# Pool engine's program in the attention block: the walk over the 32 head groups and the hand-over to the expert phase

A Trainium2 kernel in raw Bass, reviewed for correctness before it was run.

## The reference

~~~python
import numpy as np
import jax
import jax.numpy as jnp
def _softmax(x, axis=-1):
    return jax.nn.softmax(x, axis=axis)
def _gelu(x):
    return jax.nn.gelu(x, approximate=True)
def _silu(x):
    return jax.nn.silu(x)
def _sigmoid(x):
    return jax.nn.sigmoid(x)
def _layernorm(x, axis=-1, eps=1e-05):
    m = jnp.mean(x, axis=axis, keepdims=True)
    v = jnp.var(x, axis=axis, keepdims=True)
    return (x - m) / jnp.sqrt(v + eps)
def _scatter_add(tgt, idx, src, axis=0):
    return tgt.at[idx].add(src)
def _segment_sum(src, seg, n):
    return jax.ops.segment_sum(src, seg, n)
kernel_name = 'mk_flamingo_gated_d1_seqx_r4_4d35fd'
def setup_inputs(seed: int=0):
    np.random.seed(seed)
    _w = jnp.asarray
    def _rec_inputs():
        import jax
        import jax.numpy as jnp
        _rk = jax.random.key(seed)
        x = 7.22e-05 + 1 * jax.random.normal(jax.random.fold_in(_rk, 1), (16, 128, 512), jnp.float32)
        _lenS = 128 - jax.random.randint(jax.random.fold_in(_rk, 7), (16,), 0, max(1, 128 // 4) + 1, jnp.int32)
        _lenS2 = 128 - jax.random.randint(jax.random.fold_in(_rk, 8), (16,), 0, max(1, 128 // 4) + 1, jnp.int32)
        _ctx_2048P = jax.random.normal(jax.random.fold_in(_rk, 11), (16, 16, 512), jnp.float32)
        _ctx_2048c = jax.random.dirichlet(jax.random.fold_in(_rk, 511), 0.3 * jnp.ones((16,), jnp.float32), (16, 128))
        _ctx_2048t = jnp.einsum('bsk,bkd->bsd', _ctx_2048c, _ctx_2048P)
        _ctx_2048t = _ctx_2048t * jax.lax.rsqrt(jnp.mean(jnp.square(_ctx_2048t)) + 1e-12) * 0.953939
        ctx_2048 = 4.13588e-05 + 0.999923 * (_ctx_2048t + 0.3 * jax.random.normal(jax.random.fold_in(_rk, 611), (16, 128, 512), jnp.float32))
        _g = jax.random.normal(jax.random.fold_in(_rk, 9001), (2, 1), jnp.float32)
        _g = jnp.sign(_g) * jnp.maximum(jnp.abs(_g), 1.0) + (_g == 0) * 1.0
        g_xattn = _g[0]
        g_ffn = _g[1]
        return (x, ctx_2048, g_xattn, g_ffn)
    x, ctx_2048, g_xattn, g_ffn = _rec_inputs()
    def _L0_xattn_setup():
        import jax, jax.numpy as jnp
        import numpy as np
        N_HEAD = 8
        key = jax.random.key(seed)
        k1, k2, k3 = jax.random.split(key, 3)
        b, d, m = (4, 256, 512)
        c, n = (256, 512)
        q = jax.random.normal(k1, (b, d, m), dtype=jnp.float32)
        k = jax.random.normal(k2, (d // d * b, d, n), dtype=jnp.float32).reshape(b, d, n)
        v = jax.random.normal(k3, (b, c, n), dtype=jnp.float32)
        return {'q': q, 'k': k, 'v': v}
    _L0_xattn_all = _L0_xattn_setup()
    _L0_xattn_in = {k: v for k, v in _L0_xattn_all.items() if k in ()}
    del _L0_xattn_all
    def _L0_ffn_setup():
        import jax, jax.numpy as jnp
        import numpy as np
        B, S, H = (2, 256, 512)
        E, F = (16, 256)
        TOP_K = 4
        SH_F = 1408
        key = jax.random.key(seed)
        ks = jax.random.split(key, 9)
        sc = 0.02
        return {'hidden_states': jax.random.normal(ks[0], (B, S, H), dtype=jnp.float32), 'w_router': jax.random.normal(ks[1], (H, E), dtype=jnp.float32) * sc, 'w_gate': jax.random.normal(ks[2], (E, H, F), dtype=jnp.float32) * sc, 'w_up': jax.random.normal(ks[3], (E, H, F), dtype=jnp.float32) * sc, 'w_down': jax.random.normal(ks[4], (E, F, H), dtype=jnp.float32) * sc, 'w_sh_gate': jax.random.normal(ks[5], (H, SH_F), dtype=jnp.float32) * sc, 'w_sh_up': jax.random.normal(ks[6], (H, SH_F), dtype=jnp.float32) * sc, 'w_sh_down': jax.random.normal(ks[7], (SH_F, H), dtype=jnp.float32) * sc, 'w_sh_expert_gate': jax.random.normal(ks[8], (H, 1), dtype=jnp.float32) * sc}
    _L0_ffn_all = _L0_ffn_setup()
    _L0_ffn_in = {k: v for k, v in _L0_ffn_all.items() if k in ('w_router', 'w_gate', 'w_up', 'w_down', 'w_sh_gate', 'w_sh_up', 'w_sh_down', 'w_sh_expert_gate')}
    del _L0_ffn_all
    return {'x': x, 'ctx_2048': ctx_2048, 'g_xattn': g_xattn, 'g_ffn': g_ffn, 'L0_ffn_w_router': _L0_ffn_in['w_router'], 'L0_ffn_w_gate': _L0_ffn_in['w_gate'], 'L0_ffn_w_up': _L0_ffn_in['w_up'], 'L0_ffn_w_down': _L0_ffn_in['w_down'], 'L0_ffn_w_sh_gate': _L0_ffn_in['w_sh_gate'], 'L0_ffn_w_sh_up': _L0_ffn_in['w_sh_up'], 'L0_ffn_w_sh_down': _L0_ffn_in['w_sh_down'], 'L0_ffn_w_sh_expert_gate': _L0_ffn_in['w_sh_expert_gate']}
def reference(x, ctx_2048, g_xattn, g_ffn, L0_ffn_w_router, L0_ffn_w_gate, L0_ffn_w_up, L0_ffn_w_down, L0_ffn_w_sh_gate, L0_ffn_w_sh_up, L0_ffn_w_sh_down, L0_ffn_w_sh_expert_gate):
    import jax
    import jax.numpy as jnp
    def _L0_xattn_ref(q, k, v):
        import jax, jax.numpy as jnp
        import numpy as np
        N_HEAD = 8
        b, d, m = q.shape
        c = v.shape[1]
        h = N_HEAD
        qh = q.reshape(b * h, d // h, m)
        kh = k.reshape(b * h, d // h, -1)
        vh = v.reshape(b * h, c // h, -1)
        scale = 1.0 / jnp.sqrt(jnp.asarray(d // h, dtype=q.dtype))
        qk = jnp.einsum('bdm,bdn->bmn', qh, kh) * scale
        sm = jax.nn.softmax(qk, axis=-1)
        ret = jnp.einsum('bmn,bcn->bcm', sm, vh)
        return ret.reshape(b, c, m)
    def _L0_ffn_ref(hidden_states, w_router, w_gate, w_up, w_down, w_sh_gate, w_sh_up, w_sh_down, w_sh_expert_gate):
        import jax, jax.numpy as jnp
        import numpy as np
        B, S, H = (2, 256, 512)
        E, F = (16, 256)
        TOP_K = 4
        SH_F = 1408
        b, s, h = hidden_states.shape
        x = hidden_states.reshape(-1, h)
        router_logits = x @ w_router
        probs = jax.nn.softmax(router_logits, axis=-1)
        topk_w, topk_ids = jax.lax.top_k(probs, TOP_K)
        topk_w = topk_w / jnp.sum(topk_w, axis=-1, keepdims=True)
        combine = jnp.sum(jax.nn.one_hot(topk_ids, E, dtype=x.dtype) * topk_w[..., None], axis=1)
        g = jnp.einsum('th,ehf->tef', x, w_gate)
        u = jnp.einsum('th,ehf->tef', x, w_up)
        act = jax.nn.silu(g) * u
        act = act * combine[:, :, None]
        moe_out = jnp.einsum('tef,efh->th', act, w_down)
        sg = jax.nn.silu(x @ w_sh_gate) * (x @ w_sh_up)
        shared = sg @ w_sh_down
        gate = jax.nn.sigmoid(x @ w_sh_expert_gate)
        out = moe_out + gate * shared
        return out.reshape(b, s, h)
    x = x + jnp.tanh(g_xattn[0]) * _L0_xattn_ref(_layernorm(x, axis=-1), ctx_2048, ctx_2048)
    x = x + jnp.tanh(g_ffn[0]) * _L0_ffn_ref(_layernorm(x, axis=-1), L0_ffn_w_router, L0_ffn_w_gate, L0_ffn_w_up, L0_ffn_w_down, L0_ffn_w_sh_gate, L0_ffn_w_sh_up, L0_ffn_w_sh_down, L0_ffn_w_sh_expert_gate)
    return x
_drawn_inputs = setup_inputs
def setup_inputs(seed=0):
    import zlib
    import numpy as np
    out = dict(_drawn_inputs(seed))
    spreads = {}
    factors = {'L0_ffn_w_router': 4.691,
     'L0_ffn_w_gate': 4.178,
     'L0_ffn_w_up': 4.091,
     'L0_ffn_w_down': 4.087,
     'L0_ffn_w_sh_expert_gate': 8.0}
    for name, (base, spread) in spreads.items():
        noise = np.random.default_rng([zlib.crc32(name.encode()), seed]).standard_normal(out[name].shape)
        drawn = base * np.exp(spread * noise) if base else spread * noise
        out[name] = jnp.asarray(drawn.astype(out[name].dtype))
    for name, factor in factors.items():
        out[name] = (out[name] * factor).astype(out[name].dtype)
    return out
~~~

## The kernel before

This version failed with a data race:

~~~text
RaceCondition: Single-core race (core 0)
READ(max_parts1) without proper synchronization with prior op WRITE(max_parts1) which is Pool instruction #277, but this READ is only synchronized with Pool instructions through #275.
Prior Instruction I-999 :  PL TensorCopy out=[dt.float32r@max_parts1_set:[[32, 128], [16, 2], [1, 8]]] in=[dt.float32@maxima1_set:[[16, 128], [1, 16]]]  update:S[mhi_done]++1
Current Instruction I-1001 :  PL TensorTensor wait:S[mhi_done]>=2 out=[dt.float32@max_parts1_set+8:[[32, 128], [16, 2], [1, 8]]] in=[dt.float32@maxima1_set:[[16, 128], [1, 16]], dt.float32@max_parts1_set:[[32, 128], [16, 2], [1, 8]]] op=AluOpType.subtract  update:S[mlo_done]++1
~~~

Parts that the change does not touch are left out, as marked.

~~~python
from contextlib import ExitStack
import concourse.bass as bass
from concourse import mybir
F32 = mybir.dt.float32
F32R = mybir.dt.float32r
U32 = mybir.dt.uint32
I32 = mybir.dt.int32
ALU = mybir.AluOpType
ACT = mybir.ActivationFunctionType
AX_X = mybir.AxisListType.X
P = 128
class Group:
    def __init__(self, q, r):
        self.q, self.r, self.g = q, r, 4 * r + q
    def known(self):
        return isinstance(self.r, int)
    def at_least(self, n):
        return not self.known() or self.g >= n
    def before(self, n):
        return not self.known() or self.g < n
    def earlier(self):
        return Group((self.q - 1) % 4, self.r if self.q else self.r - 1)
class Chunk:
    BEFORE_EXPERTS = 4
# ... lines 25 to 33 left out
    def tile(self, t, f):
        return t if self.tiles == 1 else 2 * self.unit(t) - 4 + f
    def slot(self, t, f):
        return t % 2 if self.tiles == 1 else f
    def last_tile(self):
        return self.tile(self.ex.NT - 1, self.tiles - 1)
# ... lines 40 to 42 left out
class Experts:
    TERMS = ((0, 0), (1, 0), (0, 1))
    PIECE = 1024
# ... lines 46 to 76 left out
    def first_products(self, pe, c, t, f, piece):
        i = c.slot(t, f)
        dst, done = ((self.g_ps, self.g_done), (self.u_ps, self.u_done))[piece]
        n = 0
# ... lines 81 to 87 left out
def gated_block(nc, x, ctx_in, g_xattn, g_ffn, w_router, w_gate, w_up, w_down, ws_gate, ws_up, ws_down, w_eg, out):
    B, TOK, D = x.shape
    NE, _, FE = w_gate.shape
    FS = ws_gate.shape[1]
    HEADS = 8
    HD = TOK // HEADS
    HG = 4
    GR = HG * HD
    NG = B * HEADS // HG
    KC = D // P
    SCALE = float(HD) ** -0.5
    EPS = 1e-5
    ROWS = 3 * HD
    TOP = 4
    NCOL = NE + 1
    assert TOK == P and D == 512 and KC == 4 and HG * 32 == P and NG == 32 and FE == 256 and TOP == KC
    with ExitStack() as whole:
        def sem(name):
            return whole.enter_context(nc.semaphore(name))
        def held(stack, name, shape, dt=F32):
            return stack.enter_context(nc.sbuf_tensor(name, shape, dt))
# ... lines 109 to 121 left out
        score_ps = whole.enter_context(nc.psum_tensor("score_ps", [P, 2, 2, D], F32))
# ... lines 123 to 125 left out
        ps = lambda name, shape, dt=F32: attn.enter_context(nc.psum_tensor(name, shape, dt))
# ... lines 127 to 160 left out
        q_dram, k_dram = (nc.dram_tensor(f"{n}_dram", (B, HEADS, HD, 3, D), F32, kind="Internal").ap() for n in "qk")
        yn_dram = nc.dram_tensor("yn_dram", (B, TOK, D), F32, kind="Internal").ap()
# ... lines 163 to 197 left out
        def prepared(s):
            return s.q % 2 == 0 and s.before(NG - 4)
        def slots(eng, slot):
            for g in range(7):
                slot(Group(g % 4, g // 4))
            with eng.Fori(1, 6) as i:
                for q in (3, 4, 5, 6):
                    slot(Group(q % 4, i + q // 4))
            for g in range(27, NG):
                slot(Group(g % 4, g // 4))
        def fix_rows(eng, i):
            eng.memset(k_stack[i][:, :, :].bitcast(F32), -1.0).then_inc(fixed_rows[i], 1)
        PLACE = {6: 0, 7: 1, 0: 2, 1: 3, 2: 5, 3: 6, 4: 7, 5: 8}
        OUTPUTS, VALUES, LAST = 4, 8, 17
        def pair_of_unit(q, g, u):
            if isinstance(g, int) and g < 2:
                return u % 2
            return (q - (1 if u >= 6 else 2) + PLACE[u]) % 2
        def pair_of_outputs(s):
            return (s.q + OUTPUTS) % 2
        def bank_of_score(e):
            return e % 3 if e < VALUES else (e + 1) % 3
        def units_of(s):
            one, two = ((s.q + n) % 4 for n in (1, 2))
            found = []
            if s.known() and s.g == 0:
                found += [(1, 1, 0, u) for u in (4, 5)]
            if s.before(NG - 1):
                found += [(one, s.g + 1, s.r + (s.q + 1) // 4, u) for u in (6, 7)]
            if s.before(NG - 2):
                found += [(two, s.g + 2, s.r + (s.q + 2) // 4, u) for u in range(6)]
            return found
        def head(j):
            return j % 2, j // 2, 2 * (j % 2) + j // 2
        block = attn.enter_context(nc.Block())
        @block.sync
        def _(sp):
            def load_rows(b, j, waits):
                if waits:
                    sp.wait_ge(xn_done, b - 1)
                    sp.wait_ge(k_lo_done, b - 1)
                sp.dma_start(x_in[j], x[b]).then_inc(x_loaded[j], 16)
                sp.dma_start(k_in[j], ctx_in[b]).then_inc(k_loaded[j], 16)
            def store_halves(b, j):
                for dram, tile, parts, done, stored in ((k_dram, k_hi, slice(0, 3, 2), k_hi_done, k_stored), (k_dram, k_lo, slice(1, 2), k_lo_done, k_stored),
                                                        (q_dram, q_hi, slice(0, 2), q_hi_done, q_stored), (q_dram, q_lo, slice(2, 3), q_lo_done, q_stored)):
                    sp.wait_ge(done, b + 1)
                    dst = dram[b][:, :, parts].rearrange("h e m d -> (h e) m d")
                    src = tile[j][:, :].bitcast(F32).rearrange("p (m d) -> p m d", m=1)
                    sp.dma_start(dst, src.to_broadcast([P, dst.shape[1], D]) if dst.shape[1] > 1 else src).then_inc(stored[j], 16)
            def load_values(j, b, half):
                sp.dma_start(v_rows[j][:, :], ctx_in[b][half * GR:(half + 1) * GR, :]).then_inc(v_loaded[j], 16)
            def load_stack(i, b, half, n):
                for stack, stored, dram in ((k_stack, k_stored, k_dram), (q_stack, q_stored, q_dram)):
                    sp.wait_ge(stored[half_of_pair(i)], 32 * n + 32)
                    for hf in range(2):
                        src = dram[b][half * HG + 2 * hf:half * HG + 2 * hf + 2].rearrange("h e m d -> (e m) h d")
                        sp.dma_start(stack[i][64 * hf:64 * hf + ROWS, :, :].bitcast(F32), src).then_inc(stack_loaded[i], 16)
            def half_of_pair(i):
                return i // 2
            def store_max_rows(i, g):
                sp.wait_ge(mt_done, g + 1)
                for hf in range(2):
                    sp.dma_start(q_stack[i][64 * hf + ROWS:64 * hf + ROWS + 2, :, :].bitcast(F32),
                                 max_t[16 * hf:16 * hf + 16, :].bitcast(F32)).then_inc(max_rows[i], 16)
            for b in range(2):
                load_rows(b, b, False)
            for b in range(2):
                store_halves(b, b)
                for half in range(2):
                    sp.wait_ge(fixed_rows[2 * b + half], 1)
                    load_stack(2 * b + half, b, half, 0)
                if b == 0:
                    load_values(0, 0, 0)
                    load_values(1, 0, 1)
            load_rows(2, 0, True)
            store_max_rows(0, 0)
            def keep_y(b, j):
                sp.wait_ge(yn_done, b + 1)
                sp.dma_start(y_all[:, bass.ds(b * D, D)], x_res[j][:, :]).then_inc(y_kept[j], 16)
                sp.dma_start(yn_dram[b], yn[:, :]).then_inc(yn_stored, 16)
            def slot(s):
                if s.before(NG - 2):
                    sp.wait_ge(vm_done, s.g + 1)
                    load_values(s.q % 2, 2 * s.r + s.q // 2 + 1, s.q % 2)
                if s.q % 2 == 0:
                    b, j = 2 * s.r + s.q // 2, s.q // 2
                    if s.at_least(4):
                        keep_y(b - 2, j)
                        sp.wait_ge(y_kept[j], 16 * s.r)
                    sp.dma_start(x_res[j][:, :], x[b]).then_inc(res_loaded[j], 16)
                if s.before(NG - 1):
                    store_max_rows((s.q + 1) % 4, s.g + 1)
                if prepared(s):
                    store_halves(2 * s.r + 2 + s.q // 2, s.q // 2)
                if s.q % 2 == 1 and s.before(NG - 5):
                    load_rows(2 * s.r + 3 + s.q // 2, (s.q // 2 + 1) % 2, True)
                if s.before(NG - 4):
                    sp.wait_ge(sb_done, 16 * s.g + 16)
                    load_stack(s.q, 2 * s.r + 2 + s.q // 2, s.q % 2, s.r + 1)
            slots(sp, slot)
            sp.wait_ge(sb_done, 16 * (NG - 2))
            ex.load_chunk(sp, first_chunk, ex.w_loaded)
            for j in range(2):
                keep_y(B - 2 + j, j)
            for j in range(2):
                sp.wait_ge(y_kept[j], 16 * (B // 2))
            sp.wait_ge(yn_stored, 16 * B)
        @block.gpsimd
        def _(pool):
            def lower_keys(b, j):
                pool.wait_ge(k_hi_done, b + 1)
                pool.tensor_tensor(k_lo[j][:, :], k_in[j], k_hi[j][:, :].bitcast(F32), ALU.subtract).then_inc(k_lo_done, 1)
            def deviation(b, j):
                pool.wait_ge(mv_done, b + 1)
                pool.tensor_tensor(var_eps[:, :], mean_var[j][:, 1:2], eps[:, :], ALU.add).then_inc(ve_done, 1)
                pool.wait_ge(ve_done, b + 1)
                pool.tensor_tensor(rstd[j][:, :], var_eps[:, :], expo[:, :], ALU.pow).then_inc(rstd_done, 1)
            def prepare(b, j, n):
                pool.wait_ge(k_loaded[j], 16 * n + 16)
                pool.wait_ge(k_stored[j], 32 * n)
                deviation(b, j)
                pool.tensor_copy(k_hi[j][:, :], k_in[j]).then_inc(k_hi_done, 1)
                pool.wait_ge(rstd_done, b + 1)
                lower_keys(b, j)
                pool.tensor_scalar(xn[j][:, :], x_in[j], mean_var[j][:, 0:1], rstd[j][:, 0:1],
                                   ALU.subtract, ALU.mult).then_inc(xn_done, 1)
                pool.wait_ge(xn_done, b + 1)
                pool.wait_ge(q_stored[j], 32 * n)
                pool.sem_inc(pool_waited, 1)
                pool.tensor_copy(q_hi[j][:, :], xn[j][:, :]).then_inc(q_hi_done, 1)
                lower_queries(b, j)
            def lower_queries(b, j):
                pool.wait_ge(q_hi_done, b + 1)
                pool.tensor_tensor(q_lo[j][:, :], xn[j][:, :], q_hi[j][:, :].bitcast(F32), ALU.subtract).then_inc(q_lo_done, 1)
            pool.memset(ident[:, :], 0.0).then_inc(s_const, 1)
            pool.memset(expo[:, :], -0.5).then_inc(s_const, 1)
            pool.memset(eps[:, :], EPS).then_inc(s_const, 1)
            pool.memset(w_r[:, :, :], 0.0).then_inc(s_const, 1)
            fix_rows(pool, 0)
            fix_rows(pool, 1)
            pool.wait_ge(s_const, 4)
            deviation(0, 0)
            lower_keys(0, 0)
            pool.affine_select(out=ident[:, :], in_=ident[:, :], compare_op=ALU.not_equal, fill=1.0,
                               base=0, pattern=[[-1, P]], channel_multiplier=1).then_inc(s_const, 1)
            for j in range(2):
                pool.memset(v_t[j][:, :, :, :], 0.0).then_inc(s_const, 1)
            pool.wait_ge(s_const, 7)
            for j in range(2):
                pool.memset(v_t[j][:, :, :, HD:HD + 1], 1.0).then_inc(s_const, 1)
            deviation(1, 1)
            lower_keys(1, 1)
            fix_rows(pool, 2)
            fix_rows(pool, 3)
            def reciprocal_deviation(b):
                pool.wait_ge(mv2_done, b + 1)
                pool.tensor_tensor(var_eps2[:, :], mean_var2[:, 1:2], eps[:, :], ALU.add).then_inc(ve2_done, 1)
                pool.wait_ge(ve2_done, b + 1)
                pool.tensor_tensor(rstd2[:, :], var_eps2[:, :], expo[:, :], ALU.pow).then_inc(rstd2_done, 1)
            def normed(b, j):
                pool.wait_ge(rstd2_done, b + 1)
                if not (isinstance(b, int) and b == 0):
                    pool.wait_ge(ynt_done, b)
                    pool.wait_ge(yn_stored, 16 * b)
                pool.sem_inc(pool_waited, 1)
                pool.tensor_scalar(yn[:, :], x_res[j][:, :], mean_var2[:, 0:1], rstd2[:, 0:1],
                                   ALU.subtract, ALU.mult).then_inc(yn_done, 1)
            def split_yn(b):
                at = bass.ds(b * TOK, TOK)
                pool.wait_ge(yn32_done, b + 1)
                pool.sem_inc(pool_waited, 1)
                pool.tensor_copy(yn_t[:, 0, :, at], yn32[:, :, :]).then_inc(ynhi_done, 1)
                pool.wait_ge(ynhi_done, b + 1)
                pool.tensor_tensor(yn_t[:, 1, :, at], yn32[:, :, :], yn_t[:, 0, :, at].bitcast(F32),
                                   ALU.subtract).then_inc(ynlo_done, 1)
            def split_maxima(q, g):
                whole_max = maxima[q % 2][:, :].rearrange("p (h u) -> p h u", u=8)
                hi, lo = (max_parts[q % 2][:, :, a, :] for a in range(2))
                pool.wait_ge(max_done, 8 * g + 8)
                if not (isinstance(g, int) and g < 2):
                    pool.wait_ge(vm_done, g - 1)
                pool.sem_inc(pool_waited, 1)
                pool.tensor_copy(hi.bitcast(F32R), whole_max).then_inc(mhi_done, 1)
                pool.wait_ge(mhi_done, g + 1)
                pool.tensor_tensor(lo, whole_max, hi, ALU.subtract).then_inc(mlo_done, 1)
            def residual(b, j, n):
                pool.wait_ge(scaled_done, b + 1)
                pool.wait_ge(res_loaded[j], 16 * n + 16)
                pool.tensor_tensor(x_res[j][:, :], back[:, :], x_res[j][:, :], ALU.add).then_inc(y_done, 1)
            def slot(s):
                if has_late(s):
                    residual(batch_late(s), 1 if s.q == 1 else 0, s.r - 1 if s.q == 1 else s.r)
                if s.q % 2 == 0 and s.at_least(4):
                    split_yn(2 * s.r + s.q // 2 - 2)
                if s.before(NG - 1):
                    split_maxima((s.q + 1) % 4, s.g + 1)
                if prepared(s):
                    prepare(2 * s.r + 2 + s.q // 2, s.q // 2, s.r + 1)
                if has_late(s):
                    reciprocal_deviation(batch_late(s))
                    normed(batch_late(s), 1 if s.q == 1 else 0)
            split_maxima(0, 0)
            slots(pool, slot)
            split_yn(B - 2)
            slots(pool, slot)
            for i in range(3):
                pool.wait_ge(ex.w_hi_done, i + 1)
                pool.tensor_tensor(first_chunk.piece(ex.half(0, 1), i), first_chunk.piece(w_raw, i),
                                   first_chunk.piece(ex.half(0, 0), i).bitcast(F32), ALU.subtract).then_inc(ex.w_lo_done, 1)
            residual(B - 1, 1, B // 2 - 1)
            reciprocal_deviation(B - 1)
            normed(B - 1, 1)
            split_yn(B - 1)
        @block.scalar
        def _(act):
            act.wait_ge(k_loaded[0], 16)
            act.activation(k_hi[0][:, :], k_in[0], ACT.Copy).then_inc(k_hi_done, 1)
            def upper_queries(b, j):
                act.wait_ge(xn_done, b + 1)
                act.activation(q_hi[j][:, :], xn[j][:, :], ACT.Copy).then_inc(q_hi_done, 1)
            upper_queries(0, 0)
            act.wait_ge(k_loaded[1], 16)
            act.activation(k_hi[1][:, :], k_in[1], ACT.Copy).then_inc(k_hi_done, 1)
            upper_queries(1, 1)
            act.wait_ge(s_const, 4)
            act.dma_start(w_r[:, :, 0:NE], w_router.rearrange("(k p) e -> p k e", p=P)).then_inc(s_small, 16)
            act.dma_start(w_r[:, :, NE:NCOL], w_eg.rearrange("(k p) e -> p k e", p=P),
                          allow_slow_non_contiguous=True).then_inc(s_small, 16)
            act.dma_start(g_raw[:, 0:1], g_xattn.partition_broadcast(P)).then_inc(s_small, 16)
            act.dma_start(g_raw[:, 1:2], g_ffn.partition_broadcast(P)).then_inc(s_small, 16)
            act.wait_ge(s_small, 64)
            act.activation(tanh_g[:, :], g_raw[:, :], ACT.Tanh).then_inc(s_tanh, 1)
            def copy_out(g):
                act.wait_ge(pv_done, 4 * g + 4)
                if not (isinstance(g, int) and g == 0):
                    act.wait_ge(ot_done, g)
                act.activation(o_sb[:, :], o_ps[:, :], ACT.Copy).then_inc(o_done, 1)
            def values_and_maxima(q, g, n, bank):
                act.wait_ge(vm_done, g + 1)
                if not (isinstance(g, int) and g == 0):
                    act.wait_ge(max_rows[(q - 1) % 4], 32 * n + 32)
                act.activation(max_t[:, :], sb_ps[0:8 * HG, bank, 256:384], ACT.Copy).then_inc(mt_done, 1)
                if not (isinstance(g, int) and g < 2):
                    act.wait_ge(pv_done, 4 * g - 4)
                act.activation(v_t[q % 2][:, :, :, 0:HD],
                               sb_ps[:, bank, 0:KC * GR].rearrange("p (k h e) -> p k h e", k=KC, h=HG), ACT.Copy).then_inc(vt_done, 1)
            def copy_yn(b):
                act.wait_ge(ynt_done, b + 1)
                if not (isinstance(b, int) and b == 0):
                    act.wait_ge(ynlo_done, b)
                act.activation(yn32[:, :, :].rearrange("p k t -> p (k t)"), sb_ps[:, LAST % 3, :], ACT.Copy).then_inc(yn32_done, 1)
            def scale_back(b, bank):
                act.wait_ge(back_done, b + 1)
                if not (isinstance(b, int) and b == 0):
                    act.wait_ge(y_done, b)
                act.activation(back[:, :], sb_ps[:, bank, :], ACT.Copy, scale=tanh_g[:, 0:1]).then_inc(scaled_done, 1)
            def slot(s):
                for c in range(KC):
                    if c == 2 and s.before(NG - 1):
                        values_and_maxima((s.q + 1) % 4, s.g + 1, s.r, VALUES % 3)
                    for j in range(HG):
                        n = 16 * s.g + HG * c + j
                        act.wait_ge(sb_done, n + 1)
                        if j == 0 and (c >= 2 or s.at_least(1)):
                            act.wait_ge(pv_done, 4 * s.g + c - 1)
                        act.activation(probs[:, c % 2, head(j)[2], :], sb_ps[:, bank_of_score(HG * c + j), :],
                                       ACT.Exp, scale=SCALE).then_inc(exp_done, 1)
                    if c == 0 and s.at_least(1):
                        copy_out(s.g - 1)
                if has_back(s):
                    scale_back(batch_back(s), LAST % 3)
                if has_late(s):
                    copy_yn(batch_late(s))
            act.wait_ge(s_const, 9)
            values_and_maxima(0, 0, None, LAST % 3)
            slots(act, slot)
            def upper_weights(i):
                act.activation(first_chunk.piece(ex.half(0, 0), i), first_chunk.piece(w_raw, i),
                               ACT.Copy).then_inc(ex.w_hi_done, 1)
            act.wait_ge(ex.w_loaded, 48)
            for i in range(2):
                upper_weights(i)
            copy_out(NG - 1)
            upper_weights(2)
            scale_back(B - 1, 1)
            copy_yn(B - 1)
        @block.vector
        def _(dve):
            def statistics(j, n):
                dve.wait_ge(x_loaded[j], 16 * n + 16)
                dve.bn_stats(bn[:, j, :], x_in[j]).then_inc(bn_done, 1)
            def first_variance(b, j):
                dve.bn_aggr(mean_var[j][:, :], bn[:, j, :]).then_inc(mv_done, 1)
            for j in range(2):
                statistics(j, 0)
                dve.wait_ge(bn_done, j + 1)
                first_variance(j, j)
                dve.wait_ge(rstd_done, j + 1)
                dve.tensor_scalar(xn[j][:, :], x_in[j], mean_var[j][:, 0:1], rstd[j][:, 0:1],
                                  ALU.subtract, ALU.mult).then_inc(xn_done, 1)
                dve.wait_ge(q_hi_done, j + 1)
                dve.tensor_tensor(q_lo[j][:, :], xn[j][:, :], q_hi[j][:, :].bitcast(F32), ALU.subtract).then_inc(q_lo_done, 1)
            dve.wait_ge(s_tanh, 1)
            def unit(q, g, u):
                n = 8 * g + u
                dve.wait_ge(sa_done, n + 1)
                if u == 0 and not (isinstance(g, int) and g < 2):
                    dve.wait_ge(mlo_done, g - 1)
                dve.tensor_reduce(maxima[q % 2][:, :].rearrange("p (h u) -> p u h", u=8)[:, u, :], sa_ps[:, pair_of_unit(q, g, u), :, :],
                                  AX_X, ALU.max).then_inc(max_done, 1)
            def normalise(q, g, b, bank):
                view = bank.rearrange("p (k h e) -> p k h e", k=KC, h=HG)
                dve.wait_ge(ot_done, g + 1)
                dve.reciprocal(recip[:, :, :, :], view[:, :, :, HD:HD + 1]).then_inc(rc_done, 1)
                if q % 2 == 0 and not (isinstance(g, int) and g == 0):
                    dve.wait_ge(back_done, b)
                dve.wait_ge(rc_done, g + 1)
                dst = attn_t[:, :, (q % 2) * GR:(q % 2 + 1) * GR].rearrange("p k (h e) -> p k h e", h=HG)
                dve.tensor_tensor(dst, view[:, :, :, 0:HD], recip[:, :, :, :].to_broadcast([P, KC, HG, HD]),
                                  ALU.mult).then_inc(norm_done, 1)
            def last_statistics(b, j):
                dve.wait_ge(y_done, b + 1)
                dve.bn_stats(bn2[:, :], x_res[j][:, :]).then_inc(bn2_done, 1)
            def last_variance(b):
                dve.bn_aggr(mean_var2[:, :], bn2[:, :]).then_inc(mv2_done, 1)
            def batch_of_previous(s):
                return 2 * s.r + (s.q + 1) // 2 - 1
            def slot(s):
                q, g = s.q, s.g
                q1, q2 = (q + 1) % 4, (q + 2) % 4
                if s.known() and g == 0:
                    unit(1, 1, 4)
                    unit(1, 1, 5)
                if s.before(NG - 1):
                    unit(q1, g + 1, 6)
                    unit(q1, g + 1, 7)
                if prepared(s):
                    statistics(q // 2, s.r + 1)
                    dve.wait_ge(bn_done, 2 * s.r + q // 2 + 3)
                if has_late(s):
                    last_statistics(batch_late(s), 1 if q == 1 else 0)
                    dve.wait_ge(bn2_done, batch_late(s) + 1)
                if s.before(NG - 2):
                    unit(q2, g + 2, 0)
                if prepared(s):
                    first_variance(2 * s.r + q // 2 + 2, q // 2)
                if has_late(s):
                    last_variance(batch_late(s))
                if s.before(NG - 2):
                    unit(q2, g + 2, 1)
                if s.at_least(1):
                    normalise((q - 1) % 4, g - 1, batch_of_previous(s), sa_ps[:, pair_of_outputs(s), 0, :])
                if s.before(NG - 2):
                    for u in range(2, 6):
                        unit(q2, g + 2, u)
            for u in range(8):
                unit(0, 0, u)
            for u in range(4):
                unit(1, 1, u)
            slots(dve, slot)
            normalise(3, NG - 1, B - 1, sb_ps[:, 0, :])
            last_statistics(B - 1, 1)
            dve.wait_ge(bn2_done, B)
            last_variance(B - 1)
        @block.tensor
        def _(pe):
            pe.wait_ge(s_const, 9)
            def scores(i, g, r, u, n_th):
                n, hf, pair = 8 * g + u, 1 - n_th, pair_of_unit(i, g, u)
                if u == 0 and n_th == 0:
                    pe.wait_ge(stack_loaded[i], 64 * r + 64)
                if n_th == 0:
                    if isinstance(g, int) and g < 2:
                        if n >= 2:
                            pe.wait_ge(max_done, n - 1)
                    elif u == 2:
                        pe.wait_ge(max_done, n)
                    elif u == 3:
                        pe.wait_ge(max_done, n - 1)
                        pe.wait_ge(norm_done, g - 2)
                    else:
                        pe.wait_ge(max_done, n - 1)
                rows, at = slice(64 * hf, 64 * hf + ROWS), (u % 4) * P
                mm = pe.matmul(sa_ps[:, pair, hf, :], q_stack[i][rows, u // 4, at:at + P],
                               k_stack[i][rows, u // 4, :], start=True, stop=True)
                if n_th == 1:
                    mm.then_inc(sa_done, 1)
            def scores_t(s, c, j):
                e = HG * c + j
                n = 16 * s.g + e
                if e == 0:
                    pe.wait_ge(max_rows[s.q], 32 * s.r + 32)
                if e == 2:
                    if has_back(s.earlier()):
                        pe.wait_ge(scaled_done, batch_back(s.earlier()) + 1)
                    elif has_late(s.earlier()):
                        pe.wait_ge(yn32_done, batch_late(s.earlier()) + 1)
                    elif s.known() and s.g == 0:
                        pe.wait_ge(vt_done, 1)
                elif e == VALUES + 2:
                    if s.before(NG - 1):
                        pe.wait_ge(vt_done, s.g + 2)
                elif e in (VALUES, VALUES + 1):
                    pe.wait_ge(exp_done, n - 1)
                elif e >= 3 or s.at_least(1):
# ... lines 604 to 640 left out
            ORDER = ("TSTSTSTSV", "TSTSTSTSOV", "MTSTSTSTSV", "TSTSTSTSVL")
            FIRST_ORDER = ("TSSTSSTSSTSSV",) + ORDER[1:]
            def slot(s):
                q, g = s.q, s.g
                halves = [(unit, n_th) for unit in units_of(s) for n_th in range(2)]
# ... lines 646 to 680 left out
            for u in range(2, 4):
                for half in range(2):
                    scores(1, 1, 0, u, half)
            slots(pe, slot)
            by_values(3, NG - 1, KC - 1)
            pe.wait_ge(ex.w_lo_done, 1)
# ... lines 687 to 699 left out
def experts(nc, whole, sem, ex, y_all, yn_dram, ident, w_r, tanh_g, out):
    B, TOK, D = out.shape
    NE, FE, KC, SPAN, NT, HALF = ex.NE, ex.FE, ex.KC, ex.SPAN, ex.NT, ex.HALF
    TT = SPAN // TOK
    TOP = 4
    NCOL = NE + 1
    NSH = ex.FS // FE
    NTILE = B * TOP + NE - 1
    ROWS = NTILE * P
    FIRST = Chunk.BEFORE_EXPERTS
    BUFFER = 6 * ex.PIECE
    assert HALF == P and NSH == 5 and FE == 2 * P and NT == 4 and TT == 4 and TOK == P and B == NE
    stack = whole.enter_context(ExitStack())
    def held(at, name, shape, dt=F32):
        return at.enter_context(nc.sbuf_tensor(name, shape, dt))
    sb = lambda name, shape, dt=F32: held(stack, name, shape, dt)
    ps = lambda name, shape, dt=F32: stack.enter_context(nc.psum_tensor(name, shape, dt))
    w_raw, w_split, g_ps, u_ps = ex.w_raw, ex.w_split, ex.g_ps, ex.u_ps
    RING = 10
# ... lines 719 to 759 left out
    xs_dram = nc.dram_tensor("xs_dram", (ROWS, D), F32, kind="Internal").ap()
    res_dram = nc.dram_tensor("res_dram", (ROWS, D), F32, kind="Internal").ap()
# ... lines 762 to 782 left out
    ADDED = (1, 2, 2, 2, 2, 2, 2, 3)
    TILES_A = early[-1].last_tile() + 1
    UNITS_A = NT * FIRST
# ... lines 786 to 932 left out
    def _(act):
        def hidden(c):
            for t in range(NT):
                for f in range(c.tiles):
                    y, i, x = c.tile(t, f), c.slot(t, f), c.unit(t)
# ... lines 938 to 997 left out
    def _(dve):
# ... lines 999 to 1105 left out
        def hidden(c, t):
            for f in range(c.tiles):
                y, i = c.tile(t, f), c.slot(t, f)
# ... lines 1109 to 1117 left out
        def lower_hidden(c, t):
            for f in range(c.tiles):
                y, i = c.tile(t, f), c.slot(t, f)
# ... lines 1121 to 1182 left out
    def _(pe):
        def first_products(c, t, f):
            y = c.tile(t, f)
# ... lines 1186 to 1217 left out
        def down(c, t):
# ... lines 1219 to 1221 left out
            pe.wait_ge(h_lo_done, c.tile(t, c.tiles - 1) + 1)
# ... lines 1223 to 1336 left out
_INS = ['x', 'ctx_2048', 'g_xattn', 'g_ffn', 'L0_ffn_w_router', 'L0_ffn_w_gate', 'L0_ffn_w_up', 'L0_ffn_w_down',
        'L0_ffn_w_sh_gate', 'L0_ffn_w_sh_up', 'L0_ffn_w_sh_down', 'L0_ffn_w_sh_expert_gate']
def kernel(**inputs):
# ... lines 1340 to 1345 left out
    for name in _INS:
        a = _np.ascontiguousarray(inputs[name])
        arrays[f"in_{name}_dram"] = a
        args.append(nc.dram_tensor(f"in_{name}_dram", a.shape, _mybir.dt.from_np(a.dtype), kind="ExternalInput").ap())
    shape = tuple(inputs['x'].shape)
    args.append(nc.dram_tensor("out_0_dram", shape, _mybir.dt.float32, kind="ExternalOutput").ap())
# ... lines 1352 to 1355 left out
~~~

## The change

The Pool engine prepares key and query splits, splits score maxima into high and low parts, adds the residual and normalises the finished batches, all inside one `slot` function that `slots` drives over 32 groups. The change makes Pool walk the groups once, like the SP, ACT, DVE and PE programs. After the walk Pool splits batch `B - 2`, forms the low halves of the first expert weights, and finishes batch `B - 1`.

~~~diff
--- before.py
+++ after.py
@@ -399,9 +399,8 @@
                     normed(batch_late(s), 1 if s.q == 1 else 0)
             split_maxima(0, 0)
             slots(pool, slot)
             split_yn(B - 2)
-            slots(pool, slot)
             for i in range(3):
                 pool.wait_ge(ex.w_hi_done, i + 1)
                 pool.tensor_tensor(first_chunk.piece(ex.half(0, 1), i), first_chunk.piece(w_raw, i),
                                    first_chunk.piece(ex.half(0, 0), i).bitcast(F32), ALU.subtract).then_inc(ex.w_lo_done, 1)
~~~

## The check

The check is the build for the chip, then a run in the instruction-level simulator with its race detector on. The run must end, and the outputs must be finite and agree with the reference within bounds. The ways it can end:

A. it passes
B. a data race: two accesses to the same memory (SBUF, PSUM or DRAM) that nothing orders, a PSUM bank conflict among them
C. a semaphore race: a wait that different increments can meet, or an increment or clear that is not ordered with a wait and can change what the wait sees
D. deadlock or hang: instructions wait on each other for ever, whether the build finds the cycle, the simulator stops, or the run times out
E. NaN or inf turns up in an output or on the way
F. wrong values: finite, but they differ from the reference by more than the check allows
G. a read of memory that was never written or still holds another tile's data, or an access out of bounds
H. the build refuses the kernel: no space, an operand or instruction that the hardware rules do not allow, or a check of the builder such as low-precision accumulation
I. the chip stops the program with an error

## The review, before the run

**What the reported race says.** The failing pair waits on `mhi_done >= 2`, which is `split_maxima(1, 1)`. In one walk that wait is exact, because `split_maxima(0, 0)` gives 1 and group 1 gives 2. In a second walk the semaphore already stands at 32, so the wait orders nothing.

Counting Pool work before a second walk:
- The prologue has 19 instructions.
- `split_maxima` gives 32 × 2 = 64.
- `prepare` gives 14 × 7 = 98.
- The late work gives 15 × 4 = 60.
- `split_yn` gives 15 × 2 = 30.

That is 271. Adding one per trip of the five-trip loop (an assumption about numbering) makes the next `tensor_copy` #277. The `ynhi_done` wait in `split_yn(B - 2)` then covers through #275. Both numbers match the report. The race therefore belongs to the removed walk, and the detector had accepted Pool's whole first walk.

**Coverage of one walk.** `slots` visits 0–6, then `4i+3 … 4i+6` for i = 1..5 (7–26), then 27–31, each once.
- `prepared` holds for even groups up to 26, so `prepare` covers batches 2–15. Batches 0 and 1 come from the prologue and DVE/ACT. `xn_done`, `k_lo_done`, `q_hi_done` and `rstd_done` each end at 16.
- `split_yn` in slots runs from group 4 (batch 0) to group 30 (batch 13). The lines after the walk give 14 and 15.
- Judged from the arguments of `residual`, late work gives batch 2r−1 at q = 1 and 2r at q = 3, so 0–14. Batch 15 follows the walk. `y_done`, `yn_done` and `ynlo_done` end at 16.

**Buffers.**
- `max_parts`: Pool writes it after `vm_done >= g - 1`. The low half reads the high half after `mhi_done >= g + 1`, now never stale. Safe.
- `maxima`: DVE reuses a buffer after `mlo_done >= g - 1`, which means group g−2 is split. Safe.
- `yn`: rewritten after `ynt_done >= b` and `yn_stored >= 16*b`. SP issues only b stores before that, so no later DMA can fill the count. Safe.
- `yn32`: ACT rewrites it after `ynlo_done >= b`. `copy_yn(15)` needs 15, which `split_yn(B - 2)` supplies. Safe.
- `x_res`: SP waits `y_kept[j] >= 16*s.r` before reloading. Residual 15 waits `res_loaded[1] >= 128`, the eighth load. Safe.
- `var_eps`, `rstd2`: each chain waits on its own count, now used once per batch.

**The tail and deadlock.** SP loads the first weights after `sb_done >= 480` and ACT waits `w_loaded >= 48`. ACT raises `w_hi_done` twice, runs `copy_out(31)`, then raises it a third time. Pool turns these into three `w_lo_done`.

`copy_out(31)` needs `pv_done >= 128`. PE supplies that in `by_values(3, NG - 1, KC - 1)`, ahead of its wait on `w_lo_done`, so no cycle shows. Pool reaches `residual(B - 1, …)` only after the third split. That residual needs `scale_back(15)`, which ACT issues after that third upper half. SP's last waits, `yn_stored >= 256` and `y_kept >= 128`, match 16 `keep_y` calls and 8 per buffer.

The last `normalise` reads `sb_ps[:, 0, :]`, `scale_back` reads bank 1 and `copy_yn` reads bank 17 % 3 = 2. These banks are distinct from each other.

**Layouts and numerics.** The maxima rows go h, part, u; `store_max_rows` sends 16 rows to two stack rows of 2 × 512, matching `q_stack[i][rows, u // 4, at:at + P]`. The −1.0 rows in `k_stack` survive, since `load_stack` writes only 48 rows per half. A residual is now added once per batch, where a second walk would add it again.

**Least trusted place.** The PE tail after `pe.wait_ge(ex.w_lo_done, 1)` and the expert block are mostly not shown, and the earlier run stopped before finishing them. The change leaves them untouched, and the visible handshakes into them balance.

Chances: A 0.87, B 0.04, C 0.01, D 0.02, E 0.01, F 0.03, G 0.01, H 0.01, I 0.00.

Forecast: A

## The result

The version failed with a data race.

~~~text
RaceCondition: Single-core race (core 0)
WRITE(recip) without proper synchronization with prior op READ(recip) which is DVE instruction #384, but this WRITE is only synchronized with DVE instructions through #383.
Prior Instruction I-2553 : DVE TensorTensor wait:S[rc_done]>=31 out=[dt.float32@attn_t_set:[[512, 128], [128, 4], [1, 64]]] in=[dt.float32@score_ps_set+1024:[[2048, 128], [32, 16], [1, 16]], dt.float32@recip_set:[[16, 128], [1, 16], [0, 16]]] op=AluOpType.mult  update:S[norm_done]++1
Current Instruction I-2555 : DVE Reciprocal wait:S[ot_done]>=32 out=[dt.float32@recip_set:[[16, 128], [1, 16]]] in=[dt.float32@sb_ps_set+16:[[1536, 128], [32, 16]]]  update:S[rc_done]++1
~~~

## The repair

A later version passed the same check. Against the failing version:

~~~diff
--- before.py
+++ after.py
@@ -549,18 +549,19 @@
                     normalise((q - 1) % 4, g - 1, batch_of_previous(s), sa_ps[:, pair_of_outputs(s), 0, :])
                 if s.before(NG - 2):
                     for u in range(2, 6):
                         unit(q2, g + 2, u)
             for u in range(8):
                 unit(0, 0, u)
             for u in range(4):
                 unit(1, 1, u)
             slots(dve, slot)
+            dve.wait_ge(norm_done, NG - 1)
             normalise(3, NG - 1, B - 1, sb_ps[:, 0, :])
             last_statistics(B - 1, 1)
             dve.wait_ge(bn2_done, B)
             last_variance(B - 1)
         @block.tensor
         def _(pe):
             pe.wait_ge(s_const, 9)
             def scores(i, g, r, u, n_th):
                 n, hf, pair = 8 * g + u, 1 - n_th, pair_of_unit(i, g, u)
~~~

## Why

The deleted Pool walk is not the cause. The fault sits in the DVE program, which the change does not touch. Removing the second walk removed the race that had stopped the earlier run, and this one was then reported.

**The two instructions.** `normalise` writes the single buffer `recip` with `dve.reciprocal`, waits `rc_done >= g + 1`, and reads `recip` in a `tensor_tensor` that raises `norm_done`. The next `normalise` starts with `dve.wait_ge(ot_done, g + 1)` and writes `recip` again. Nothing inside `normalise` waits on `norm_done`, which the previous multiply raises.

The report's `rc_done>=31` is group 30, called from slot 31. Its `ot_done>=32` is group 31, the call after `slots(dve, slot)`. The PSUM input at `sb_ps_set+16` matches `sb_ps[:, 0, :]` with `HD` = 16.

**The number.** DVE instructions through group 30's multiply:
- prologue: 2 × 4 = 8
- `unit` reductions: 32 × 8 = 256
- first statistics and variances: 14 × 2 = 28
- last statistics and variances: 15 × 2 = 30, taking late work as batches 0–14 (`has_late` is not printed)
- `normalise`, groups 0–30: 31 × 2 = 62

The sum is 384, counting from 1. So #383 is group 30's reciprocal and #384 its multiply. DVE's `rc_done >= 31` wait covers through #383 only.

**Why earlier groups pass.** For groups 0–28 the protection comes through PE. In slot g, after `normalise` of group g−1, DVE runs units 2–5 of group g+2. For unit 3, PE waits `pe.wait_ge(norm_done, g - 2)` with that unit's own group, which is `norm_done >= g`, the multiply just issued. DVE then waits on that unit's `sa_done`, so it learns that the multiply finished.

These units are guarded by `s.before(NG - 2)`, so they stop after slot 29. In slot 31, as counted above, late work comes before `normalise` of group 30. DVE waits there on `bn2_done`, raised by a DVE instruction later than group 29's multiply. The report's "through" numbering suggests this covers that multiply.

Between group 30's multiply and group 31's reciprocal there is only `ot_done >= 32`. The report shows that wait does not carry the multiply's completion. PE's transpose code is not printed, so the report decides this point.

**The repair.** The one added line is `dve.wait_ge(norm_done, NG - 1)`. At that point DVE has issued exactly 31 `norm_done` increments, all from `normalise`. A value of 31 therefore needs all of them, group 30's multiply included.

It waits only on earlier DVE work, so it adds no cycle. It is a real completion wait and cures the hazard. The passing run shows that no other change was needed for the check.

**Not settled.** No run shows whether the version with two Pool walks would have reported this race had it gone further. Its DVE lines are the same.

## On a chip

The code lets group 31's reciprocals be written with no wait on the completion of group 30's multiply; if they landed early, part of batch 15's attention would be scaled by wrong but finite factors. Whether DVE can really overtake its own earlier read is not shown: the Trainium skill's page "VectorE: DVE Perf Modes" measures stale same-engine reads after a write, not this write after a read, and the `ot_done` wait may leave ample time.

## The review in hindsight

The review correctly tied the earlier report to the removed walk and cleared the Pool buffers. Its miss was at the DVE tail: "The last `normalise` reads `sb_ps[:, 0, :]`, `scale_back` reads bank 1 and `copy_yn` reads bank 17 % 3 = 2. These banks are distinct from each other." It compared PSUM banks and never asked what orders `recip`, a single SBUF scratch that each `normalise` writes and then reads.

The printed code showed where to look, though whether `ot_done` carried the multiply's completion depended on PE lines left out. `normalise` has no `norm_done` wait, the protection arrives through unit 3 of group g+2, and `s.before(NG - 2)` ends those units two slots early. After slot 31's multiply the next DVE wait is only `ot_done`.

Least trust went to the PE tail and the expert block partly because "the earlier run stopped before finishing them". The earlier report did not vouch for the visible DVE tail either.

The Pool count also leaned on one extra instruction per loop trip. DVE runs the same loop and reaches 384 with no such addition, so that assumption lacks support, although the conclusion about the walk held.

## What to carry to other kernels

When a fix removes the first reported race, review the tails of all engines, because the earlier report does not clear the code outside its pair. For each single-buffered scratch, name the wait that orders the next write after the last read, on the same engine too. If that wait comes indirectly through another engine's work, check the last trips and the code after the loop, where guards such as `s.before(NG - 2)` drop that work.
